# A change to a kernel

A Trainium2 kernel in raw Bass. Each change is traced through the code before it is run; then its result is given, and at the end why.

## The inputs

The reference program's inputs, by name, type and shape:

~~~text
L0_attn_x: float32 [2, 1024, 512]
L0_attn_log_decay: float32 [16]
L0_attn_Wq: float32 [512, 512]
L0_attn_Wk: float32 [512, 512]
L0_attn_Wv: float32 [512, 512]
L0_attn_Wo: float32 [512, 512]
L0_attn_Wg1: float32 [512, 32]
L0_attn_Wg2: float32 [32, 512]
L0_attn_norm_w: float32 [512]
L0_ffn_W1: float32 [2048, 512]
L0_ffn_W2: float32 [512, 2048]
L0_ffn_W3: float32 [2048, 512]
L1_attn_z: float32 [4, 512, 512]
L1_attn_W_bc: float32 [128, 512]
L1_attn_W_dt: float32 [512, 64]
L1_attn_b_dt: float32 [512]
L1_attn_A_log: float32 [512, 32]
L1_attn_D_param: float32 [512]
L1_ffn_w_gate_up: float32 [4096, 512]
L1_ffn_w_down: float32 [512, 2048]
~~~

## The kernel

This version passes the check below. Parts that the changes do not touch are left out, as marked.

~~~python
from contextlib import ExitStack
import concourse.bass as bass
from concourse import mybir
F32 = mybir.dt.float32
F32R = mybir.dt.float32r
BF16 = mybir.dt.bfloat16
I32 = mybir.dt.int32
ALU = mybir.AluOpType
ACT = mybir.ActivationFunctionType
P = 128
D = 512
KD = D // P
BATCH, SEQ = 2, 1024
TOK = BATCH * SEQ
TT = 512
NT = TOK // TT
TILES_PER_SEQ = SEQ // TT
HID = 2048
NH, HD = 16, 32
HPT = P // HD
CH = 128
CPT = TT // CH
NS = 32
RK = 64
EPS = 1e-5
LOG_EXP = "natural_log_exp_and_others"
HC = 4
NC = HID // P
UNITS = NC // HC
SW = 64
NSL = D // SW
E_DIFF, E_POS, E_MASK, E_REV = (i * P for i in range(4))
EW = E_REV + 1
C_ID, C_HEAD, C_HAD, C_SUM = (i * P for i in range(4))
C_EPS = 4 * P
CW = C_EPS + 1
SLOTS = 3
class Prog:
    def __init__(self, nc, ctx):
        self.nc, self.ctx = nc, ctx
    def sb(self, name, shape, dt=F32):
        return self.ctx.enter_context(self.nc.sbuf_tensor(name, shape, dt))
    def ps(self, name, shape, dt=F32):
        return self.ctx.enter_context(self.nc.psum_tensor(name, shape, dt))
    def sem(self, name):
        return self.nc.alloc_semaphore(name)
def tok(t):
    return slice(t * TT, (t + 1) * TT)
def three_passes(pe, out, w_hi, w_lo, x_hi, x_lo, first, last):
    pe.matmul(out, w_hi, x_hi, start=first, stop=False)
    pe.matmul(out, w_hi, x_lo, start=False, stop=False)
    return pe.matmul(out, w_lo, x_hi, start=False, stop=last)
def attention_phase(nc, x, en, cn, w13b, w13x, x_dram, aw_d, ld_tok, ld_feat, ld_cols, wg1_d, wg2_d, nw_d, w2n, w2h):
    with ExitStack() as ctx:
# ... lines 55 to 113 left out
        def by_piece(k, whole, count, piece):
            return (whole, count) if k == KD - 1 else (piece, k + 1)
        FIRST = (["q"] * KD + ["had0"] * 2 + ["k"] * KD + ["v"] * CPT + ["gate"] * KD + ["had1"] * 2
                 + ["kT"] * CPT)
        SECOND = (["q"] * KD + ["had0"] * 2 + ["norm"] * KD + ["k"] * KD + ["v"] * CPT + ["gate"] * KD
                  + ["had1"] * 2 + ["kT"] * CPT + ["wo"] * KD)
        NEXT = (["mp"] + ["q"] * 2 + ["mb"] + ["q"] * 2 + ["had0"] * 2 + ["vp"] + ["norm"] * KD + ["vb"] + ["k"] * KD
                + ["v"] * CPT + ["gate"] * KD + ["had1"] * 2 + ["kT"] * CPT + ["wo"] * KD)
        TAIL = ["norm"] * KD + ["wo"] * KD
        PER_ROUND = [FIRST, SECOND] + [NEXT] * (NT - 2) + [TAIL]
        ITEMS = sum(PER_ROUND, [])
        STAGES = NC.bit_length() - 1
        BF = 2 * STAGES
        assert STAGES % 2 == 0 and NSL == 2 * NT
        def by_dve(items):
            return sum(n in ("kT", "wo", "mb") for n in items)
        def taken(g):
            n = by_dve(ITEMS[:g + 1])
            return (s_dt, n) if by_dve(ITEMS[g:g + 1]) else (s_at, g + 1 - n)
        class Round:
            def __init__(self, t):
                self.t, self.prev, self.items = t, t - 1, PER_ROUND[t]
                self.first, self.tail, self.norms_x = t == 0, t == NT, self.items is NEXT
                self.base = sum(len(items) for items in PER_ROUND[:t])
            def at(self, name, m=0):
                return self.base + [i for i, n in enumerate(self.items) if n == name][m]
            def done(self, name, m=0):
                return self.at(name, m) + 1
            def bank(self, name, m=0):
                return proj[:, self.at(name, m) % 2]
            def out(self, name, m=0):
                return taken(self.at(name, m))
        ROUNDS = [Round(t) for t in range(NT + 1)]
        BLOCKS = 2 * NC
        def group(n):
            return range(SLOTS * n, min(SLOTS * n + SLOTS, BLOCKS))
        def beside_chunks(t):
            return group(3 * t - 2)
        def beside_k(t):
            return group(3 * t - 1)
        def beside_outputs(t):
            return group(3 * t)
        with nc.Block() as block:
            @block.sync
            def _(sp):
                def load_x(t):
                    sp.dma_start(x[:, :, t * TT:(t + 1) * TT], x_dram[:, :, t * TT:(t + 1) * TT]).then_inc(s_x[t], 16)
                def load_slice(j):
                    sp.dma_start(had[0][:, :, :].rearrange("p c d -> p (c d)"), w2n[:, j, :]).then_inc(s_w2, 16)
                def load_w(i):
                    if i >= 2:
                        sp.wait_ge(s_wl, i - 1)
                    sp.dma_start(raws[i % 2][:, :, :], aw_d[i]).then_inc(s_aw[i], 16)
# ... lines 167 to 183 left out
                def store_slice(j):
                    sp.wait_ge(s_had, 2 * j + 2)
                    sp.dma_start(w2h[:, :, j * SW:(j + 1) * SW], had[1][:, :, :]).then_inc(s_w2h, 16)
# ... lines 187 to 193 left out
                def store_blocks(blocks):
                    for i in blocks:
                        sp.wait_ge(s_bo, i + 1)
                        sp.dma_start(w13x[1, i // 2, i % 2], pre[:, i % SLOTS]).then_inc(s_bs[i % SLOTS], 16)
# ... lines 198 to 222 left out
                    def bank(name, m=0):
                        g = rd.at(name, m)
                        if g >= 2:
                            pe.wait_ge(*taken(g - 2))
                        return rd.bank(name, m)
# ... lines 228 to 237 left out
                    def mean_parts():
                        out = bank("mp")
                        pe.wait_ge(*ROUNDS[rd.prev].out("wo", KD - 1))
                        for k in range(KD):
                            mm = pe.matmul(out[k * HD:(k + 1) * HD, :], const[:, C_SUM:C_SUM + HD], x[:, k, tok(t - 2)],
                                           tile_position=(0, k * HD))
                        mm.then_inc(s_pj, 1)
# ... lines 245 to 251 left out
                    def sum_of_parts(name, parts):
                        out = bank(name)
                        pe.wait_ge(*rd.out(parts))
                        pe.matmul(out, const[:, C_SUM:C_SUM + P], part[:, :]).then_inc(s_pj, 1)
# ... lines 256 to 262 left out
                    def outputs():
                        for m in range(KD):
                            project("wo", 3, m, onh, onl, (lambda k: [(s_ol, KD * rd.prev + k + 1)]) if m == 0 else None)
# ... lines 266 to 379 left out
            def _(act):
                def weight_high(i):
                    act.wait_ge(s_aw[i], 16)
                    act.copy(aw_hi[:, i], raws[i % 2][:, :, :]).then_inc(s_wh, 1)
                def decays_of_features():
                    act.wait_ge(s_early, 48)
                    for m in range(KD):
                        act.activation(qdec[:, m, :], early[:, E_POS:E_POS + P], ACT.Exp,
                                       scale=ldf[:, m:m + 1]).then_inc(s_dexp, 1)
                    act.activation(cdec[:, :], ldf, ACT.Exp, scale=float(CH)).then_inc(s_dexp, 1)
                def decays_of_columns():
                    act.wait_ge(s_kd, 16)
                    act.activation(kdec[:, :], kdec[:, :], ACT.Exp,
                                   scale=early[:, E_REV:E_REV + 1]).then_inc(s_dexp, 1)
                def decays_of_heads(heads):
                    for j, m in heads:
                        h = m * HPT + j
                        act.activation(dmask[:, j, m, :], early[:, E_DIFF:E_DIFF + P], ACT.Exp,
                                       scale=ldt[:, h:h + 1]).then_inc(s_dexp, 1)
                def body(rd):
                    t = rd.t
                    def take(name, out, f, scale=1.0, ms=range(KD)):
                        for m in ms:
                            act.wait_ge(s_pj, rd.done(name, m))
                            act.activation(out[:, m, :], rd.bank(name, m), f, scale=scale).then_inc(s_at, 1)
                    def blocks_high(blocks):
                        for i in blocks:
                            act.wait_ge(s_bl[i % SLOTS], 16 * (i // SLOTS + 1))
                            act.copy(pre[:, i % SLOTS, 0].bitcast(F32R), pre[:, i % SLOTS, 1]).then_inc(s_bh, 1)
                    def take_parts(name):
                        act.wait_ge(s_pj, rd.done(name))
                        act.mul(part[:, :], rd.bank(name), float(HD) / D).then_inc(s_at, 1)
# ... lines 412 to 435 left out
                    def high_of_normed():
                        act.wait_ge(s_pj, rd.base if rd.tail else rd.done("v", CPT - 1))
                        for k in range(KD):
                            act.wait_ge(s_on, KD * rd.prev + k + 2)
                            act.copy(onh[:, k], on[:, k]).then_inc(s_oh, 1)
# ... lines 441 to 511 left out
                HEADS = [(j, m) for j in range(HPT) for m in range(KD)]
# ... lines 513 to 516 left out
                def blocks_low(blocks):
                    for i in blocks:
                        pool.wait_ge(s_bh, i + 1)
                        raw = pre[:, i % SLOTS, 1]
                        pool.tensor_tensor(raw.bitcast(F32R), raw, pre[:, i % SLOTS, 0], ALU.subtract).then_inc(s_bo, 1)
# ... lines 522 to 589 left out
                    def scale_x():
                        dve.wait_ge(s_lr, t - 1)
                        for k in range(KD):
                            xt = x[:, k, tok(t - 2)]
                            dve.tensor_tensor(xt, xt, lsq[:, 0], ALU.mult).then_inc(s_ln, 1)
                    def low_of_normed():
                        for k in range(KD):
                            dve.wait_ge(s_oh, KD * rd.prev + k + 1)
                            dve.tensor_tensor(onl[:, k], on[:, k], onh[:, k].bitcast(F32), ALU.subtract).then_inc(s_ol, 1)
                    def add_outputs():
                        for m in range(KD):
                            dve.wait_ge(s_pj, rd.done("wo", m))
                            xt = x[:, m, tok(rd.prev)]
                            dve.tensor_tensor(xt, xt, rd.bank("wo", m), ALU.add).then_inc(s_dt, 1)
# ... lines 604 to 628 left out
                        dve.wait_ge(s_ln, KD * (t - 1))
                    for c in range(CPT):
                        dve.wait_ge(s_pj, rd.done("kT", c))
                        dve.tensor_tensor(kd[:, c, :], rd.bank("kT", c), kdec[:, :], ALU.mult)\
                           .then_inc(s_dt, 1)
                    if not rd.first:
                        add_outputs()
                    dve.wait_ge(*rd.out("gate", KD - 1))
                    dve.wait_ge(s_st, (CPT + 1) * t + 1)
                    for c in range(CPT):
                        n = CPT * t + c
                        for j in range(HPT):
                            dve.wait_ge(s_sc, HPT * n + j + 1)
                            dve.tensor_tensor(pr[:, j], scores[:, j], dmask[:, j], ALU.mult).then_inc(s_pr, 1)
                        dve.wait_ge(s_u, n + 1)
                        for m in range(KD):
                            mm = dve.scalar_tensor_tensor(out=st[:, m], in0=st[:, m], scalar=cdec[:, m:m + 1],
                                                          in1=u_ps[:, m], op0=ALU.mult, op1=ALU.add)
                        mm.then_inc(s_st, 1)
                        dve.wait_ge(s_o, n + 1)
                        gated = sig[:, :, c * CH:(c + 1) * CH]
                        dve.scalar_tensor_tensor(out=gated, in0=gated, scalar=1.0, in1=o_ps[:, :, :],
                                                 op0=ALU.add, op1=ALU.mult).then_inc(s_og, 1)
                        dve.wait_ge(s_st, n + t + 2)
                for rd in ROUNDS:
                    body(rd)
QD = P // NS
QB = 32 // QD
JB = P // 32
SPO = JB * QB
NO = NT * KD
STEPS = NO * SPO
BY_POOL = JB - 1
NO_STEP = -10 ** 6
PIECES = 6 * HC
PER_PASS = UNITS * PIECES
CHUNKS = 2 * NT * NC
LAST_UNIT = 2 * NT * UNITS - 1
FIRST_TICK = -24
SCAN_TICK, SCAN_SPAN = 124, 530
LAST_TICK = 2 * NT * PER_PASS + 24
ALONE = (UNITS, LAST_UNIT + 1)
DOWN_PIECES = [(m, part) for m in range(KD) for part in range(HC // 2)]
PIECE_AT, GATE_END, UP_END, DOWN_END = {}, {}, {}, {}
def put(tick, kind, unit, which):
    PIECE_AT[tick] = kind, unit, which
    if kind == "down":
        if which[1] == HC // 2 - 1:
            DOWN_END[unit, which[0]] = tick
    elif which % 4 == 1:
        GATE_END[HC * unit + which // 4] = tick
    elif which % 4 == 3:
        UP_END[HC * unit + which // 4] = tick
for u_ in range(LAST_UNIT + 2):
    t_ = PIECES * u_
    if u_ in ALONE:
        down_at_ = list(range(2 * KD))
        order_ = sorted(DOWN_PIECES, key=lambda d: d[1])
    else:
        down_at_ = [4 * m + 2 + part for m, part in DOWN_PIECES]
        order_ = DOWN_PIECES
    if u_:
        for pos_, d_ in zip(down_at_, order_):
            put(t_ + pos_, "down", u_ - 1, d_)
    if u_ <= LAST_UNIT:
        for i_, pos_ in enumerate(pos for pos in range(PIECES) if pos not in down_at_):
            put(t_ + pos_, "gate_up", u_, i_)
ADD_TICK = {key: tick + (key[0] + 1 not in ALONE) for key, tick in DOWN_END.items()}
ADD_AT = {tick: key for key, tick in ADD_TICK.items()}
NORM_TILE = (2, 3, 0, 1, 0, 2, 3, 1, 0, 2, 1, 3, 2, 3)
NORM_SCRATCH = (1, 1, 0, 1, 1, 0, 1, 1, 0, 0, 1, 1, 0, 0)
PASSES_BEFORE_NORM = (0, 0, 1, 2, 2, 3, 4, 4, 5, 5, 6, 6, 7, 7)
NORM_WIDE = (2, 2, 2, 2, 1, 2, 2, 1, 1, 1, 1, 2, 2, 2)
NORM_BEFORE_FFN = (None, None, 0, 1, 4, 7, 9, 11)
NORM_AFTER_SCAN = NORM_BEFORE_FFN[NT:]
NORM_BEFORE_SCAN = (2, 3, 5, 6)
NORM_AT_END = (8, 10, 12, 13)
ZERO_MEAN = NORM_BEFORE_SCAN + NORM_AT_END
WITH_MEAN = [e for e in range(len(NORM_TILE)) if e not in ZERO_MEAN]
PASS_BEFORE = {e: p for es, first in ((NORM_BEFORE_SCAN, 0), (NORM_AT_END, NT)) for p, e in enumerate(es, first)}
MEAN_PARTS_TICK = {0: 9, 1: 16, 4: 269, 7: 449, 9: 537, 11: 662}
MEAN_TICK = {0: 9, 1: 16, 4: 273, 7: 453, 9: 541, 11: 662}
VAR_PARTS_TICK = (12, 19, 105, 210, 281, 306, 402, 461, 498, 549, 594, 665, 690, 777)
VAR_TICK = (12, 19, 105, 212, 283, 308, 404, 465, 500, 551, 596, 665, 692, 777)
SPLIT_TICK = (FIRST_TICK, 36, 163, 282, 374, 469, 556, 667)
RANK_TICK = (108, 216, 312, 408)
DT_TICK = ((110, 116, 118, 120), (221, 225, 229, 233), (317, 321, 325, 329), (413, 417, 421, 425))
STATES_TICK = ((112, 114), (234, 236), (330, 332), (426, 428))
SOFT_TICK = (((111, (0,)), (121, (1, 2, 3))), ((234, (0, 1, 2, 3)),), ((330, (0, 1, 2, 3)),), ((426, (0, 1, 2, 3)),))
PARTS_TICK = ((113, 129, 137, 145), (236, 244, 252, 260), (332, 340, 348, 356), (428, 435, 442, 449))
PARTS_STEPS = (0, 1, 2, 1, 3, 5, 6, 8)
PARTS_STEPS_FIRST = (0, 0, 1, 1, 1, 2, 3, 5)
PRE_TICK = tuple(8 + 22 * i for i in range(NC))
def at_tick(ticks):
    return {tick: i for i, tick in enumerate(ticks)}
def at_tick_by_m(ticks, step=None):
    return {tick + (0 if step is None else (PARTS_STEPS if t or m else PARTS_STEPS_FIRST)[step]): (t, m)
            for t, row in enumerate(ticks) for m, tick in enumerate(row)}
def stretch(start, width):
    return [start + k // width for k in range(KD)]
MEAN_PARTS_AT = {tick: e for e, tick in MEAN_PARTS_TICK.items()}
MEAN_AT = {tick: e for e, tick in MEAN_TICK.items()}
VAR_PARTS_AT, VAR_AT = at_tick(VAR_PARTS_TICK), at_tick(VAR_TICK)
CENTRE_AT, SQUARE_AT, SCALE_AT, FIRST_SQUARE = {}, {}, {}, {}
for e_, w_ in enumerate(NORM_WIDE):
    if e_ in ZERO_MEAN:
        squares_ = [ADD_TICK[PASS_BEFORE[e_] * UNITS + UNITS - 1, k] + 1 for k in range(KD)]
    else:
        squares_ = stretch(MEAN_TICK[e_] + 3 - w_ + (w_ == 1), w_)
        for k_, tick_ in enumerate(stretch(MEAN_TICK[e_] + 1, w_)):
            CENTRE_AT.setdefault(tick_, []).append((e_, k_))
    FIRST_SQUARE[e_] = squares_[0]
    for k_, tick_ in enumerate(squares_):
        SQUARE_AT.setdefault(tick_, []).append((e_, k_))
    for k_, tick_ in enumerate(stretch(VAR_TICK[e_] + 1, w_)):
        SCALE_AT.setdefault(tick_, []).append((e_, k_))
SCALE_TICK_END = {e: VAR_TICK[e] + 1 + (KD - 1) // w for e, w in enumerate(NORM_WIDE)}
SPLIT_AT = {b_ + k_: (p_, k_) for p_, b_ in enumerate(SPLIT_TICK) if p_ for k_ in range(KD)}
RANK_AT = at_tick(RANK_TICK)
RANK_COPY_AT = {tick + (t > 0): t for t, tick in enumerate(RANK_TICK)}
DT_AT = at_tick_by_m(DT_TICK)
STATES_AT = at_tick_by_m(STATES_TICK)
SIZE_AT, INPUT_AT, HIGH_AT, DELTA_STORE_AT, REST_AT, MID_AT, LOW_AT, PARTS_STORE_AT = (
    at_tick_by_m(PARTS_TICK, step) for step in range(8))
SOFT_AT = {tick: (t_, ms) for t_, row in enumerate(SOFT_TICK) for tick, ms in row}
PRE_AT = at_tick(PRE_TICK)
TANH_AT, HIDDEN_AT, H_SPLIT_AT = ({tick + n: idx for idx, tick in ends.items()}
                                  for ends, n in ((GATE_END, 1), (UP_END, 1), (UP_END, 2)))
W13_HIGH_AT = {UP_END[idx - 2] + 1: idx for idx in range(2, NC)}
RAW13_AT = {tick + 2: idx + 2 for tick, idx in W13_HIGH_AT.items() if idx + 2 < NC}
RAW13_AT.update({-8: 2, -2: 3})
W13_STORE_AT = {tick + 3: idx for tick, idx in W13_HIGH_AT.items()}
W13_STORE_AT.update({-8: 0, -2: 1})
W13_LOAD_AT = {}
W2_LOAD_AT = {}
for idx_ in range(NC, CHUNKS):
    for branch_, ends_ in enumerate((GATE_END, UP_END)):
        W13_LOAD_AT.setdefault(ends_[idx_ - 2] + 1, []).append((idx_, branch_))
for u_ in range(UNITS, LAST_UNIT + 1):
    for m_ in range(KD):
        W2_LOAD_AT.setdefault(DOWN_END[u_ - 1 - (u_ == UNITS), m_] + 1, []).append((u_, m_))
PARTS_BEFORE_NORM = [sum(low < FIRST_SQUARE[e] for low in LOW_AT) for e in range(len(NORM_TILE))]
EXP_TANH = "exp_and_others"
def bank_of(name, key):
    if name == "down":
        return key[1] if key[0] + 1 in ALONE else 0
    return 3 if name in ("mean_parts", "mean", "var_parts", "var") and key == NORM_AFTER_SCAN[-1] else 0
TURN, TURNS = {}, [0, 0, 0, 0]
for tick_ in range(FIRST_TICK, LAST_TICK):
    for name_, at_ in (("mean_parts", MEAN_PARTS_AT), ("mean", MEAN_AT), ("var_parts", VAR_PARTS_AT), ("var", VAR_AT), ("rank", RANK_AT), ("states", STATES_AT), ("dt", DT_AT)):
        if tick_ in at_:
            b_ = bank_of(name_, at_[tick_])
            TURN[name_, at_[tick_]] = TURNS[b_]
            TURNS[b_] += 1
    if tick_ in ADD_AT:
        b_ = bank_of("down", ADD_AT[tick_])
        TURN["down", ADD_AT[tick_]] = TURNS[b_]
        TURNS[b_] += 1
def step_at(tick):
    n = tick - SCAN_TICK
    if n < 0:
        return n
    if n >= SCAN_SPAN:
        return n - SCAN_SPAN + STEPS
    s = n * STEPS // SCAN_SPAN
    return s if n == 0 or (n - 1) * STEPS // SCAN_SPAN < s else NO_STEP
def tile_of(o):
    return o // KD
def place(s):
    o, q = divmod(s, SPO)
    return o, q // JB, q % JB
def column(s):
    o, q = divmod(s, SPO)
    return (o % KD) * SPO + q
def carried(s):
    return tile_of(s // SPO) % TILES_PER_SEQ > 0
def keeps(s):
    return tile_of(s // SPO) % TILES_PER_SEQ < TILES_PER_SEQ - 1
def pairs_kept(s):
    return sum(keeps(2 * i) for i in range(s // 2 + 1))
def by_dve(s):
    return s - s // JB
def spread_turn(s):
    quad, j = divmod(s, JB)
    if j == BY_POOL:
        return JB * quad - 3 if quad else 0
    return JB * quad + 2 + j - (quad == STEPS // JB - 1)
def trunk_phase(nc, x, w13a, w2a, w13x, w2b, sel_d, ysel_d, bsel_d, wall_d, wdt_d, fp_d, al_d, out):
    w2x = nc.dram_tensor("w2_split", (2, UNITS, KD, P, HC, 2, P), F32, kind="Internal").ap()
    parts_d = nc.dram_tensor("delta_x_parts", (NO, P, 3, TT), BF16, kind="Internal").ap()
    delta_d = nc.dram_tensor("delta", (NO, QB * QD, JB, TT), F32, kind="Internal").ap()
    ND, NU, NB, NH, NC_, NR, LAG = 2, 2, 2, 6, 7, 6, 4
    W13, RH = 2, 6
    with ExitStack() as ctx:
        p = Prog(nc, ctx)
        with ExitStack() as shared:
            q = Prog(nc, shared)
            soft_x = q.sb("soft_in_x_hi", [P, 2, KD, TT])
            delta_x = q.sb("delta_in_x_lo", [P, 2, KD, TT])
            w2_odd = q.sb("w2_odd_units", [P, KD, HC, 2, P], F32R)
            sg = q.sb("silu_in_h_lo", [P, RH, TT])
        xh = p.sb("x_hi", [P, 2, KD, TT], F32R)
        xl = p.sb("x_lo", [P, 2, KD, TT], F32R)
        hs = p.sb("h_states", [P, NH, TT])
        db = p.sb("d_b", [P, NB, TT])
        hl = p.sb("h_lo", [P, RH, TT], F32R)
        w13 = p.sb("w13", [P, W13, 2, 2, KD * P], F32R)
        w2 = p.sb("w2", [P, KD, HC, 2, P], F32R)
        hh = p.sb("h_hi", [P, RH, TT], F32R)
# ... lines 838 to 894 left out
        banks = [bank[:, :], da[:, 0], da[:, 1], uu[:, 0]]
        def bank_for(name, key):
            return banks[bank_of(name, key)]
        def taken(name, key):
            return s_bank[bank_of(name, key)], TURN[name, key] + 1
        def w2_of(unit):
            return w2_odd if unit < UNITS and unit % 2 else w2
        def layer_tile(unit):
            return divmod(unit // UNITS, NT)
        def squares_of(e):
            return soft_x[:, NORM_SCRATCH[e]]
        def soft_of(t):
            return soft_x[:, t % 2]
        def delta_of(t):
            return delta_x[:, t % 2]
        with nc.Block() as block:
            @block.sync
            def _(sp):
                def constants():
                    for place_, source in ((sel[:, :, :], sel_d), (ysel[:, :, :], ysel_d), (bsel[:, :], bsel_d),
                                           (wall[:, :, :], wall_d), (wdt[:, :], wdt_d), (feat[:, 0:2 * KD], fp_d),
                                           (a[:, :], al_d)):
                        sp.dma_start(place_, source).then_inc(s_const, 16)
                def raw13_load(idx):
                    if idx >= 2:
                        sp.wait_ge(s_lo13, idx - 1)
                    sp.dma_start(raw13[idx % 2], w13a[:, idx]).then_inc(s_raw13[idx % 2], 16)
                def raw2_load(idx):
                    if idx >= 2:
                        sp.wait_ge(s_lo2, idx - 1)
                    sp.dma_start(raw2[idx % 2], w2a[:, idx]).then_inc(s_raw2[idx % 2], 16)
                def w13_store(idx):
                    sp.wait_ge(s_lo13, idx + 1)
                    sp.dma_start(w13x[0, idx].rearrange("b p s t -> p b (s t)"),
                                 w13[:, idx % W13].bitcast(F32).rearrange("p b s t -> p b (s t)"))\
                      .then_inc(s_st13[idx % W13], 16)
                def w2_store(idx):
                    unit, c = divmod(idx, HC)
                    sp.wait_ge(s_lo2, idx + 1)
                    sp.dma_start(w2x[0, unit, :, :, c].rearrange("m p s t -> p m (s t)"),
                                 w2_of(unit)[:, :, c].bitcast(F32).rearrange("p m s t -> p m (s t)"))\
                      .then_inc(s_st2[unit], 16)
# ... lines 937 to 955 left out
                def pre_load(c):
                    if c:
                        sp.wait_ge(s_bo, c)
                    sp.dma_start(pre[:, 0], w2b[:, c]).then_inc(s_bl, 16)
                def pre_store(c):
                    sp.wait_ge(s_bo, c + 1)
                    sp.dma_start(w2x[1, c // HC, :, :, c % HC].rearrange("m p s t -> p m (s t)"),
                                 pre_hl.rearrange("p m s t -> p m (s t)")).then_inc(s_bs, 16)
                def delta_store(t, m):
                    n = KD * t + m
                    sp.wait_ge(s_de, n + 1)
                    sp.dma_start(delta_d[n].rearrange("d j t -> j d t"), delta_of(t)[:, m]).then_inc(s_ds, 16)
                def parts_store(t, m):
                    n = KD * t + m
                    sp.wait_ge(s_p3, n + 1)
                    sp.dma_start(parts_d[n], parts[:, :, :]).then_inc(s_wr, 16)
                    sp.wait_ge(s_ds, 16 * (n + 1))
# ... lines 973 to 987 left out
                def tile_out(e):
                    t = NORM_TILE[e]
                    for k in range(KD):
                        sp.wait_ge(s_x, KD * e + k + 1)
                        sp.dma_start(out[:, k, tok(t)], x[:, k, tok(t)]).then_inc(s_out, 16)
# ... lines 993 to 997 left out
                for tick in range(FIRST_TICK, LAST_TICK):
# ... lines 999 to 1021 left out
                    if s == -4:
                        for pair in range(NR // 2):
                            delta_load(pair)
                    if s >= 0 and s % 2 == 1 and s + NR - 1 < STEPS:
                        delta_load((s + NR - 1) // 2)
                    o, step = divmod(s, SPO)
# ... lines 1028 to 1034 left out
            def _(pe):
# ... lines 1036 to 1057 left out
                def down(unit, m, c):
                    idx = HC * unit + c
                    if c == 0:
                        if unit == LAST_UNIT:
                            pe.wait_ge(s_hs, STEPS)
                        pe.wait_ge(s_bank[bank_of("down", (unit, m))], TURN["down", (unit, m)])
                        if unit >= UNITS:
# ... lines 1065 to 1073 left out
                def ffn(tick, half):
                    if tick in PIECE_AT:
                        kind, unit, which = PIECE_AT[tick]
                        if kind == "down":
                            down(unit, which[0], 2 * which[1] + half)
                        else:
                            gate_up(unit, which, half)
                def mean_parts(e):
                    t = NORM_TILE[e]
                    pe.wait_ge(s_bank[bank_of("mean_parts", e)], TURN["mean_parts", e])
                    if e == 0:
                        pe.wait_ge(s_cm, 2)
                    if e in NORM_AFTER_SCAN:
                        pe.wait_ge(s_yo, KD * (t + 1))
                    for k in range(KD):
                        mm = pe.matmul(bank_for("mean_parts", e)[k * HD:(k + 1) * HD, :], ones[:, 0:HD], x[:, k, tok(t)],
                                       tile_position=(0, k * HD))
                    mm.then_inc(s_mp, 1)
                def mean_of(e):
                    pe.wait_ge(s_bank[bank_of("mean", e)], TURN["mean", e])
                    pe.matmul(bank_for("mean", e), ones[:, 0:P], mean[:, :]).then_inc(s_m, 1)
                def var_parts(e):
                    pe.wait_ge(s_bank[bank_of("var_parts", e)], TURN["var_parts", e])
                    for k in range(KD):
                        pe.wait_ge(s_q, KD * e + k + 1)
                        mm = pe.matmul(bank_for("var_parts", e)[k * HD:(k + 1) * HD, :], ones[:, 0:HD], squares_of(e)[:, k],
                                       tile_position=(0, k * HD))
                    mm.then_inc(s_vp, 1)
                def var_of(e):
                    pe.wait_ge(s_bank[bank_of("var", e)], TURN["var", e])
                    pe.matmul(bank_for("var", e), ones[:, 0:P], rstd[:, :]).then_inc(s_v, 1)
                def rank_of(t, half):
                    if half == 0:
                        pe.wait_ge(s_const, 112)
                        pe.wait_ge(s_bank[0], TURN["rank", t])
                    for k in range(2 * half, 2 * half + 2):
                        pe.wait_ge(s_x, KD * NORM_BEFORE_SCAN[t] + k + 1)
                        mm = pe.matmul(bank[:, :], wall[:, k, :], x[:, k, tok(t)], start=(k == 0), stop=(k == KD - 1))
                    if half:
                        mm.then_inc(s_rm, 1)
                def states_of(t, i):
                    pe.wait_ge(s_bank[0], TURN["states", (t, i)])
                    r = slice(RK + i * NS, RK + (i + 1) * NS)
                    pe.matmul(bank[:, :], bsel[r, :], rbc[r, :]).then_inc(s_bc, 1)
                def dt_of(t, m):
                    pe.wait_ge(s_bank[0], TURN["dt", (t, m)])
                    pe.matmul(bank[:, :], wdt[:, m * P:(m + 1) * P], rbc[0:RK, :]).then_inc(s_dt, 1)
                def bank_turn(tick, half):
                    if tick in MEAN_PARTS_AT and half == 0:
                        mean_parts(MEAN_PARTS_AT[tick])
                    if tick in MEAN_AT and half == (tick in MEAN_PARTS_AT):
                        mean_of(MEAN_AT[tick])
                    if tick in VAR_PARTS_AT and half == 0:
                        var_parts(VAR_PARTS_AT[tick])
                    if tick in VAR_AT and half == (tick in VAR_PARTS_AT):
                        var_of(VAR_AT[tick])
                    if tick in RANK_AT:
                        rank_of(RANK_AT[tick], half)
                    if tick in STATES_AT and half == 0:
                        states_of(*STATES_AT[tick])
                    if tick in DT_AT and half == 0:
                        dt_of(*DT_AT[tick])
                def spread_input(s):
                    o, r, j = place(s)
                    i = spread_turn(s)
                    if s % SPO in (BY_POOL, 0):
                        pe.wait_ge(s_ld[o % 2], 48 * (o // 2 + 1))
                    if i == 2:
                        pe.wait_ge(s_us, 1)
                    elif i == 3:
                        pe.wait_ge(s_us, 2)
                    elif i > 3:
                        quad, turn = divmod(i - NU - 2, JB)
                        if turn == BY_POOL and quad + 3 > STEPS // JB:
                            pe.wait_ge(s_db, by_dve(JB * quad + JB) + 1)
                        elif turn == BY_POOL:
                            pe.wait_ge(s_us, quad + 3)
                        else:
                            pe.wait_ge(s_db, by_dve(JB * quad + turn) + 1)
                    pe.matmul(uu[:, i % NU], sel[:, r, :], stk[:, o % 2, j]).then_inc(s_uu, 1)
                def sum_states(quad):
                    s = JB * quad
                    o, r, _ = place(s)
                    pe.wait_ge(s_hc, s + JB)
                    if r == 0 and o >= 1:
                        pe.wait_ge(s_yo, o)
                    for j in range(JB):
                        mm = pe.matmul(yb[j * 32:(j + 1) * 32, :], ysel[:, r, :], hc[:, (s + j) % NC_],
                                       start=(r == 0), stop=(r == QB - 1), skip_group_check=True,
                                       tile_position=(0, j * 32))
                    mm.then_inc(s_ys, 1)
                for tick in range(FIRST_TICK, LAST_TICK):
                    s = step_at(tick)
                    if s == -1:
                        spread_input(BY_POOL)
                        spread_input(JB + BY_POOL)
                    if 0 <= s + 1 < STEPS and (s + 1) % JB != BY_POOL:
                        spread_input(s + 1)
                    if 0 <= s and s % JB == 2 and s + 2 * JB + 1 < STEPS:
                        spread_input(s + 2 * JB + 1)
                    bank_turn(tick, 0)
                    ffn(tick, 0)
                    bank_turn(tick, 1)
                    if s >= LAG and (s - LAG) % JB == JB - 1 and s - LAG < STEPS:
                        sum_states((s - LAG) // JB)
                    ffn(tick, 1)
            @block.scalar
            def _(act):
                def a_neg():
                    act.wait_ge(s_const, 112)
                    act.activation(a[:, :], a[:, :], ACT.Exp).then_inc(s_a, 1)
                    act.wait_ge(s_a, 1)
                    act.mul(a[:, :], a[:, :], -1.0).then_inc(s_a, 1)
                def w13_high(idx):
                    act.wait_ge(s_raw13[idx % 2], 16 * (idx // 2 + 1))
                    if idx >= W13:
                        act.wait_ge(s_u, idx - W13 + 1)
                        act.wait_ge(s_st13[idx % W13], 16 * (idx // W13))
                    act.copy(w13[:, idx % W13, :, 0], raw13[idx % 2]).then_inc(s_hi13, 1)
                def w2_high(idx):
                    act.wait_ge(s_raw2[idx % 2], 16 * (idx // 2 + 1))
                    raw, mean_of_row = raw2[idx % 2].rearrange("p (m t) -> p m t", m=KD), wmean[:, idx % 2:idx % 2 + 1]
                    unit, c = divmod(idx, HC)
                    if unit >= 2:
                        act.wait_ge(s_y, KD * (unit - 1))
                        act.wait_ge(s_st2[unit - 2], 16 * HC)
                    act.activation(w2_of(unit)[:, :, c, 0], raw, ACT.Copy, scale=-1.0 / D, accum_out=mean_of_row)\
                       .then_inc(s_wm, 1)
                    act.wait_ge(s_wm, idx + 1)
                    act.activation(raw, raw, ACT.Identity, bias=mean_of_row).then_inc(s_wc, 1)
                    act.wait_ge(s_wc, idx + 1)
                    act.copy(w2_of(unit)[:, :, c, 0], raw).then_inc(s_hi2, 1)
                def pre_high(i):
                    act.wait_ge(s_bl, 16 * i + 16)
                    if i:
                        act.wait_ge(s_bs, 16 * i)
                    act.activation(pre_hl[:, :, 0], pre_raw, ACT.Copy, scale=-1.0 / D, accum_out=wmean[:, 2:3]).then_inc(s_bm, 1)
                    act.wait_ge(s_bm, i + 1)
                    act.activation(pre[:, 0], pre[:, 0], ACT.Identity, bias=wmean[:, 2:3]).then_inc(s_bc2, 1)
                    act.wait_ge(s_bc2, i + 1)
                    act.copy(pre_hl[:, :, 0].bitcast(F32R), pre_raw).then_inc(s_bh, 1)
                def tanh(idx):
                    act.wait_ge(s_g, idx + 1)
                    if idx >= RH:
                        act.wait_ge(s_y, KD * ((idx - RH) // HC + 1))
                    act.activation(sg[:, idx % RH], gate[:, :], ACT.Tanh, scale=0.5).then_inc(s_th, 1)
                def h_high(idx):
                    act.wait_ge(s_h, idx + 1)
                    act.copy(hh[:, idx % RH], sg[:, idx % RH]).then_inc(s_hh, 1)
                def mean_parts(e):
                    act.wait_ge(s_mp, WITH_MEAN.index(e) + 1)
                    if e:
                        act.wait_ge(s_x, KD * e)
                    act.mul(mean[:, :], bank_for("mean_parts", e), HD / D).then_inc(s_bank[bank_of("mean_parts", e)], 1)
                def mean_copy(e):
                    act.wait_ge(s_m, WITH_MEAN.index(e) + 1)
                    act.copy(mean[:, :], bank_for("mean", e)).then_inc(s_bank[bank_of("mean", e)], 1)
                def var_parts(e):
                    act.wait_ge(s_vp, e + 1)
                    if e:
                        act.wait_ge(s_x, KD * e)
                    act.mul(rstd[:, :], bank_for("var_parts", e), HD / D).then_inc(s_bank[bank_of("var_parts", e)], 1)
                def inverse_root(e):
                    act.preload_act_table_set(LOG_EXP)
                    act.wait_ge(s_v, e + 1)
                    act.activation(rstd[:, :], bank_for("var", e), ACT.Ln, bias=eps).then_inc(s_bank[bank_of("var", e)], 1)
                    act.wait_ge(*taken("var", e))
                    act.activation(rstd[:, :], rstd[:, :], ACT.Exp, scale=-0.5).then_inc(s_r, 1)
                    act.preload_act_table_set(EXP_TANH)
                def square(e, k):
                    if e in ZERO_MEAN:
                        act.wait_ge(*taken("down", (PASS_BEFORE[e] * UNITS + UNITS - 1, k)))
                    else:
                        act.wait_ge(s_c, KD * WITH_MEAN.index(e) + k + 1)
                    if k == 0 and e:
                        act.wait_ge(s_v, e)
                        act.wait_ge(s_u, NC * PASSES_BEFORE_NORM[e])
                        act.wait_ge(s_p3, PARTS_BEFORE_NORM[e])
                    act.activation(squares_of(e)[:, k], x[:, k, tok(NORM_TILE[e])], ACT.Square).then_inc(s_q, 1)
                def x_high(f, k):
                    if f >= 2:
                        act.wait_ge(s_x, KD * NORM_BEFORE_FFN[f] + k + 1)
                    if f >= 2 and k == 0:
                        act.wait_ge(s_u, NC * (f - 1))
                        if f < 2 + NT:
                            act.wait_ge(s_p3, KD * (f - 1))
                            act.wait_ge(s_ds, 16 * KD * (f - 1))
                    act.copy(xh[:, f % 2, k], x[:, k, tok(f % NT)]).then_inc(s_xh, 1)
                def rank_copy(t):
                    act.wait_ge(s_rm, t + 1)
                    act.copy(rbc[:, :], bank[:, :]).then_inc(s_bank[0], 1)
                def states_copy(t, i):
                    act.wait_ge(s_bc, 2 * t + i + 1)
                    if t >= 2:
                        act.wait_ge(s_hc, KD * SPO * (t - 1))
                    act.copy((brep, crep)[i][:, t % 2], bank[:, :]).then_inc(s_bank[0], 1)
                def dt_take(t, m):
                    act.wait_ge(s_dt, KD * t + m + 1)
                    if m == 0:
                        act.wait_ge(s_u, NC * (t + 1))
                    act.activation(soft_of(t)[:, m], bank[:, :], ACT.Abs, bias=bdt[:, m:m + 1]).then_inc(s_ab, 1)
                    act.activation(delta_of(t)[:, m], bank[:, :], ACT.Relu, bias=bdt[:, m:m + 1]).then_inc(s_bank[0], 1)
                def soft(t, ms):
                    n, part = KD * t + ms[-1] + 1, soft_of(t)[:, ms[0]:ms[-1] + 1]
                    act.wait_ge(s_ab, n)
                    act.activation(part, part, ACT.Exp, scale=-1.0).then_inc(s_ex, len(ms))
                    act.preload_act_table_set(LOG_EXP)
                    act.wait_ge(s_ex, n)
                    act.activation(part, part, ACT.Ln, bias=1.0).then_inc(s_so, len(ms))
                    act.preload_act_table_set(EXP_TANH)
                def part_high(t, m):
                    n = KD * t + m
                    act.wait_ge(s_du, n + 1)
                    if n:
                        act.wait_ge(s_wr, 16 * n)
                    act.copy(parts[:, 0], soft_of(t)[:, m]).then_inc(s_p0, 1)
                def part_mid(t, m):
                    act.wait_ge(s_p1, KD * t + m + 1)
                    act.copy(parts[:, 1], soft_of(t)[:, m]).then_inc(s_p2, 1)
                def decay(s):
                    pair = s // 2
                    if s % 2 == 0:
                        act.wait_ge(s_dr[pair % (NR // 2)], 16 * (pair // (NR // 2) + 1))
                    if s >= ND:
                        act.wait_ge(s_hs, s - ND + 1)
                    act.activation(da[:, s % ND], dring[:, s % NR], ACT.Exp,
                                   scale=a[:, column(s):column(s) + 1]).then_inc(s_da, 1)
                def copy_input(quad):
                    i = spread_turn(JB * quad + BY_POOL)
                    act.wait_ge(s_uu, i + 1)
                    if quad:
                        act.wait_ge(s_dp, quad)
                    act.copy(us[:, :], uu[:, i % NU]).then_inc(s_us, 1)
                def carry(s):
                    act.wait_ge(s_hs, s + 2)
                    act.copy(last[:, column(s):column(s) + 2], hs[:, s % NH:s % NH + 2, TT - 1]).then_inc(s_ca, 1)
                act.preload_act_table_set(EXP_TANH)
                for tick in range(FIRST_TICK, LAST_TICK):
                    s = step_at(tick)
                    if s == -1:
                        copy_input(0)
                        copy_input(1)
                    if 0 <= s < STEPS and s % JB == BY_POOL and s // JB + 2 < STEPS // JB:
                        copy_input(s // JB + 2)
                    if 0 <= s + 1 < STEPS:
                        decay(s + 1)
                    if tick in MEAN_PARTS_AT:
                        mean_parts(MEAN_PARTS_AT[tick])
                    if tick in MEAN_AT:
                        mean_copy(MEAN_AT[tick])
                    if tick in VAR_PARTS_AT:
                        var_parts(VAR_PARTS_AT[tick])
                    if tick in VAR_AT:
                        inverse_root(VAR_AT[tick])
                    if tick in RANK_COPY_AT:
                        rank_copy(RANK_COPY_AT[tick])
                    if tick in STATES_AT:
                        states_copy(*STATES_AT[tick])
                    if tick in DT_AT:
                        dt_take(*DT_AT[tick])
                    if tick in TANH_AT:
                        tanh(TANH_AT[tick])
                    if tick in H_SPLIT_AT:
                        h_high(H_SPLIT_AT[tick])
                    if s >= 4 and s % 2 == 0 and s - 4 < STEPS and keeps(s - 4):
                        carry(s - 4)
                    for e, k in SQUARE_AT.get(tick, ()):
                        square(e, k)
                    if tick in SPLIT_AT:
                        x_high(*SPLIT_AT[tick])
                    if tick == FIRST_TICK:
                        for k in range(KD):
                            x_high(0, k)
                        w13_high(0)
                        w13_high(1)
                    if tick == 9:
                        a_neg()
                    if tick in W13_HIGH_AT:
                        w13_high(W13_HIGH_AT[tick])
                    if (tick - 1) % 6 == 0 and 0 <= (tick - 1) // 6 < NC:
                        w2_high((tick - 1) // 6)
                    if tick in SOFT_AT:
                        soft(*SOFT_AT[tick])
                    if tick in HIGH_AT:
                        part_high(*HIGH_AT[tick])
                    if tick in MID_AT:
                        part_mid(*MID_AT[tick])
                    if tick - 3 in PRE_AT:
                        pre_high(PRE_AT[tick - 3])
            @block.vector
            def _(dve):
                def x_low_of_first():
                    for k in range(KD):
                        dve.wait_ge(s_xh, k + 1)
                        dve.tensor_tensor(xl[:, 0, k], x[:, k, tok(0)], xh[:, 0, k].bitcast(F32),
                                          ALU.subtract).then_inc(s_xl, 1)
                def w13_low_of_first():
                    dve.wait_ge(s_hi13, 1)
                    dve.tensor_tensor(w13[:, 0, :, 1], raw13[0], w13[:, 0, :, 0].bitcast(F32),
                                      ALU.subtract).then_inc(s_lo13, 1)
                def silu(idx):
                    dve.wait_ge(s_th, idx + 1)
                    dve.scalar_tensor_tensor(out=sg[:, idx % RH], in0=sg[:, idx % RH], scalar=1.0, in1=gate[:, :],
                                             op0=ALU.add, op1=ALU.mult).then_inc(s_sg, 1)
                def hidden(idx):
                    dve.wait_ge(s_sg, idx + 1)
                    dve.wait_ge(s_u, idx + 1)
                    dve.scalar_tensor_tensor(out=sg[:, idx % RH], in0=sg[:, idx % RH], scalar=0.5, in1=up[:, :],
                                             op0=ALU.mult, op1=ALU.mult).then_inc(s_h, 1)
                def add(unit, m):
                    xt = x[:, m, tok(layer_tile(unit)[1])]
                    dve.wait_ge(s_y, KD * unit + m + 1)
                    dve.tensor_tensor(xt, xt, bank_for("down", (unit, m)), ALU.add)\
                       .then_inc(s_bank[bank_of("down", (unit, m))], 1)
                def centre(e, k):
                    xt = x[:, k, tok(NORM_TILE[e])]
                    if k == 0:
                        dve.wait_ge(*taken("mean", e))
                    dve.tensor_tensor(xt, xt, mean[:, :], ALU.subtract).then_inc(s_c, 1)
                def scale(e, k):
                    xt = x[:, k, tok(NORM_TILE[e])]
                    if k == 0:
                        dve.wait_ge(s_r, e + 1)
                    dve.tensor_tensor(xt, xt, rstd[:, :], ALU.mult).then_inc(s_x, 1)
                def step_size(t, m):
                    dve.wait_ge(s_so, KD * t + m + 1)
                    dve.wait_ge(*taken("dt", (t, m)))
                    dve.tensor_tensor(delta_of(t)[:, m], delta_of(t)[:, m], soft_of(t)[:, m], ALU.add).then_inc(s_de, 1)
                def step_input(t, m):
                    dve.wait_ge(s_de, KD * t + m + 1)
                    dve.tensor_tensor(soft_of(t)[:, m], delta_of(t)[:, m], x[:, m, tok(t)], ALU.mult).then_inc(s_du, 1)
                def inject(s):
                    i = spread_turn(s)
                    if s % (KD * SPO) == 0:
                        dve.wait_ge(*taken("states", (s // (KD * SPO), 0)))
                    dve.wait_ge(s_uu, i + 1)
                    if by_dve(s) >= NB:
                        dve.wait_ge(s_hs, s - 1 if s % JB else s - 2)
                    dve.tensor_tensor(db[:, by_dve(s) % NB], uu[:, i % NU], brep[:, tile_of(s // SPO) % 2],
                                      ALU.mult).then_inc(s_db, 1)
                def scan(s):
                    dve.wait_ge(s_da, s + 1)
                    if s % JB == BY_POOL:
                        dve.wait_ge(s_dp, s // JB + 1)
                        data = dp[:, (s // JB) % 2]
                    else:
                        dve.wait_ge(s_db, by_dve(s) + 1)
                        data = db[:, by_dve(s) % NB]
                    if s >= NH:
                        dve.wait_ge(s_hc, s - NH + 1)
                        if keeps(s - NH):
# ... lines 1425 to 1444 left out
                for tick in range(FIRST_TICK, LAST_TICK):
                    s = step_at(tick)
                    if 0 <= s < STEPS:
                        scan(s)
                    if 0 <= s + 1 < STEPS and (s + 1) % JB != BY_POOL:
                        inject(s + 1)
                    if tick in TANH_AT:
                        silu(TANH_AT[tick])
                    if tick in HIDDEN_AT:
                        hidden(HIDDEN_AT[tick])
                    if tick in ADD_AT:
                        add(*ADD_AT[tick])
                    if SPO <= s < STEPS and s % SPO == LAG + 1 or s == STEPS + LAG:
                        leave(s // SPO - 1)
                    for e, k in CENTRE_AT.get(tick, ()):
# ... lines 1460 to 1470 left out
            def _(pool):
                def w13_low(idx):
                    pool.wait_ge(s_hi13, idx + 1)
                    if idx == 1:
                        pool.wait_ge(s_lo13, 1)
                    pool.tensor_tensor(w13[:, idx % W13, :, 1], raw13[idx % 2], w13[:, idx % W13, :, 0].bitcast(F32),
                                       ALU.subtract).then_inc(s_lo13, 1)
                def w2_low(idx):
                    pool.wait_ge(s_hi2, idx + 1)
                    unit, c = divmod(idx, HC)
                    pool.tensor_tensor(w2_of(unit)[:, :, c, 1], raw2[idx % 2].rearrange("p (m t) -> p m t", m=KD),
                                       w2_of(unit)[:, :, c, 0].bitcast(F32), ALU.subtract).then_inc(s_lo2, 1)
                def pre_low(i):
                    pool.wait_ge(s_bh, i + 1)
                    pool.tensor_tensor(pre_hl[:, :, 1].bitcast(F32R), pre_raw, pre_hl[:, :, 0], ALU.subtract).then_inc(s_bo, 1)
                def h_low(idx):
                    pool.wait_ge(s_hh, idx + 1)
                    pool.tensor_tensor(hl[:, idx % RH], sg[:, idx % RH], hh[:, idx % RH].bitcast(F32),
                                       ALU.subtract).then_inc(s_hl, 1)
# ... lines 1490 to 1495 left out
                def part_rest(t, m):
                    rest = soft_of(t)[:, m]
                    pool.wait_ge(s_p0, KD * t + m + 1)
                    pool.tensor_tensor(rest, rest, parts[:, 0], ALU.subtract).then_inc(s_p1, 1)
                def part_low(t, m):
                    pool.wait_ge(s_p2, KD * t + m + 1)
                    pool.tensor_tensor(parts[:, 2], soft_of(t)[:, m], parts[:, 1], ALU.subtract).then_inc(s_p3, 1)
# ... lines 1503 to 1518 left out
                for tick in range(FIRST_TICK, LAST_TICK):
                    s = step_at(tick)
                    if s == -1:
                        inject(0)
                        inject(1)
                    if 0 <= s - 1 < STEPS:
                        times_c(s - 1)
                    if s >= JB and s % JB == 0 and s // JB + 1 < STEPS // JB:
                        inject(s // JB + 1)
                    if tick in H_SPLIT_AT:
                        h_low(H_SPLIT_AT[tick])
                    if tick in SPLIT_AT:
                        x_low(*SPLIT_AT[tick])
# ... lines 1532 to 1543 left out
def program(nc, x_d, en, cn, w2n, aw, ld_tok, ld_feat, ld_cols, wg1_d, wg2_d, nw_d, w13a, sel_d, ysel_d, bsel_d,
            wall_d, wdt_d, fp_d, al_d, w13b, w2b, out):
    w13x = nc.dram_tensor("w13_split", (2, NC, 2, P, 2, KD * P), F32, kind="Internal").ap()
    w2h = nc.dram_tensor("w2_hadamard", (P, HID // P, D), F32, kind="Internal").ap()
# ... lines 1548 to 1552 left out
def kernel(**inputs):
# ... lines 1554 to 1557 left out
    def rows(w):
        return np.ascontiguousarray(w.reshape(w.shape[0] // P, P, w.shape[1]).transpose(1, 0, 2))
    def chunked(w1t, w3t):
        both = np.stack([rows(w1t), rows(w3t)], axis=1).reshape(P, 2, KD, NC, P)
        return np.ascontiguousarray(both.transpose(0, 3, 1, 2, 4)).reshape(P, NC, 2, D)
    n = {k: np.asarray(v) for k, v in inputs.items()}
    f = np.float32
    i = np.arange(P)
# ... lines 1566 to 1591 left out
    arrays = {
# ... lines 1593 to 1602 left out
        "wg2": np.tile(n["L0_attn_Wg2"], (KD, 1)),
# ... lines 1604 to 1616 left out
    args = [nc.dram_tensor(f"in_{k}", a.shape, mybir.dt.from_np(a.dtype), kind="ExternalInput").ap()
            for k, a in arrays.items()]
    out = nc.dram_tensor("out_t", (P, KD, TOK), F32, kind="ExternalOutput").ap()
    program(nc, *args, out)
    r = run_bass_kernel_spmd(nc, [{f"in_{k}": a for k, a in arrays.items()}], core_ids=[0])
    got = r.results[0]["out_t"]
    return np.ascontiguousarray(got.transpose(2, 1, 0)).reshape(BATCH, SEQ, D)
~~~

## The check

Each version is built for the chip and then run in the instruction-level simulator with its race detector on. The run must end, and the outputs must be finite and agree with the reference within bounds. A version can fail by a data race, a semaphore race, a deadlock, NaN or inf, wrong values, a read of memory that it has not written, or a refusal by the build. The simulator fills memory that was never written with NaN and refuses most reads of bytes that still belong to an earlier tile.

## Change 1, to the kernel above

~~~diff
--- before.py
+++ after.py
@@ -713,7 +713,7 @@
 SPLIT_TICK = (FIRST_TICK, 36, 163, 282, 374, 469, 556, 667)
 RANK_TICK = (108, 216, 312, 408)
 DT_TICK = ((110, 116, 118, 120), (221, 225, 229, 233), (317, 321, 325, 329), (413, 417, 421, 425))
-STATES_TICK = ((112, 114), (234, 236), (330, 332), (426, 428))
+STATES_TICK = ((112, 114), (235, 237), (331, 333), (427, 429))
 SOFT_TICK = (((111, (0,)), (121, (1, 2, 3))), ((234, (0, 1, 2, 3)),), ((330, (0, 1, 2, 3)),), ((426, (0, 1, 2, 3)),))
 PARTS_TICK = ((113, 129, 137, 145), (236, 244, 252, 260), (332, 340, 348, 356), (428, 435, 442, 449))
 PARTS_STEPS = (0, 1, 2, 1, 3, 5, 6, 8)
@@ -747,6 +747,7 @@
 RANK_AT = at_tick(RANK_TICK)
 RANK_COPY_AT = {tick + (t > 0): t for t, tick in enumerate(RANK_TICK)}
 DT_AT = at_tick_by_m(DT_TICK)
+DT_TAKE_AT = {tick + (key[0] > 0): key for tick, key in DT_AT.items()}
 STATES_AT = at_tick_by_m(STATES_TICK)
 SIZE_AT, INPUT_AT, HIGH_AT, DELTA_STORE_AT, REST_AT, MID_AT, LOW_AT, PARTS_STORE_AT = (
     at_tick_by_m(PARTS_TICK, step) for step in range(8))
@@ -1167,12 +1168,13 @@
                     if s == -1:
                         spread_input(BY_POOL)
                         spread_input(JB + BY_POOL)
-                    if 0 <= s + 1 < STEPS and (s + 1) % JB != BY_POOL:
-                        spread_input(s + 1)
-                    if 0 <= s and s % JB == 2 and s + 2 * JB + 1 < STEPS:
-                        spread_input(s + 2 * JB + 1)
+                        spread_input(0)
                     bank_turn(tick, 0)
                     ffn(tick, 0)
+                    if -1 <= s < STEPS - 2 and (s + 2) % JB != BY_POOL:
+                        spread_input(s + 2)
+                    if s >= -1 and (s + 1) % JB == 2 and s + 2 * JB + 2 < STEPS:
+                        spread_input(s + 2 * JB + 2)
                     bank_turn(tick, 1)
                     if s >= LAG and (s - LAG) % JB == JB - 1 and s - LAG < STEPS:
                         sum_states((s - LAG) // JB)
@@ -1317,6 +1319,10 @@
                         copy_input(s // JB + 2)
                     if 0 <= s + 1 < STEPS:
                         decay(s + 1)
+                    if tick in TANH_AT:
+                        tanh(TANH_AT[tick])
+                    if tick in H_SPLIT_AT:
+                        h_high(H_SPLIT_AT[tick])
                     if tick in MEAN_PARTS_AT:
                         mean_parts(MEAN_PARTS_AT[tick])
                     if tick in MEAN_AT:
@@ -1329,12 +1335,8 @@
                         rank_copy(RANK_COPY_AT[tick])
                     if tick in STATES_AT:
                         states_copy(*STATES_AT[tick])
-                    if tick in DT_AT:
-                        dt_take(*DT_AT[tick])
-                    if tick in TANH_AT:
-                        tanh(TANH_AT[tick])
-                    if tick in H_SPLIT_AT:
-                        h_high(H_SPLIT_AT[tick])
+                    if tick in DT_TAKE_AT:
+                        dt_take(*DT_TAKE_AT[tick])
                     if s >= 4 and s % 2 == 0 and s - 4 < STEPS and keeps(s - 4):
                         carry(s - 4)
                     for e, k in SQUARE_AT.get(tick, ()):
~~~

### Trace

1. The hunks, in order.
   - `STATES_TICK` rows t = 1..3 each move one tick later: 235/237, 331/333, 427/429. This touches PSUM `bank`, `s_bank[0]`, `s_bc`, `brep`/`crep` and the table `TURN`.
   - The new `DT_TAKE_AT` maps each `dt` take to its tick, plus 1 for t > 0.
   - PE: `spread_input(0)` goes into the s == -1 block. `spread_input(s + 2)` and `spread_input(s + 2*JB + 2)` now stand after `ffn(tick, 0)`. This touches `uu`, `stk`, `s_uu`, and waits on `s_us`, `s_db`, `s_ld`.
   - ACT: `tanh` and `h_high` move ahead of `mean_parts`. This touches `sg`, `hh`, `s_th`, `s_hh`.
   - ACT: `dt_take` reads from `DT_TAKE_AT`. This touches `soft_x`, `delta_x`, `s_ab`, `s_bank[0]`.

2. Constants: QD = 4, QB = 8, JB = 4, SPO = 32, NO = 16, STEPS = 512, PIECES = 24. The scan covers ticks 124 to 653. Because 512 < 530, every step is met exactly once and some ticks give NO_STEP. s = -1 occurs only at tick 123. NO_STEP fails both `-1 <= s` and `s >= -1`.

3. Does the new code issue the same spreads in the same order?
   - Old: 3, 7, 0 (s=-1), 1 (s=0), 2 (s=1), 11 (s=2), 4 (s=3), 5, 6, 15.
   - New: 3, 7, 0, 1 (s=-1), 2 (s=0), 11 (s=1, since (1+1)%4 == 2), 4 (s=2), 5 (s=3), 6 (s=4), 15 (s=5).
   - The order is identical. `spread_turn` gives 0,1,2,3,4,5,6,7,8,9, so the slots `i % NU` and the `s_uu` counts match the issue order.
   - At the end, step 511 goes at s = 501 (i = 505), 504/505/506 take i = 506/507/508, and 508/509/510 take i = 509/510/511, the last at s = 508. The bound `s < STEPS - 2` admits s = 509, whose step 511 is a pool step and is skipped. Nothing is lost or doubled.

4. Can a spread one step earlier wait on work that lies behind it? `spread_input` waits for the consumer of turn i-2.
   - i=2 waits `s_us` 1 and i=3 waits `s_us` 2. Both copies are issued by ACT at s=-1, and `copy_input(1)` needs `s_uu` 2, which steps 3 and 7 gave already, plus `s_dp` 1 from Pool's `inject(0)` at s=-1.
   - i=4 (s=0) waits `s_db` 1: DVE `inject(0)` at s=-1.
   - i=5 (s=1) waits `s_db` 2: `inject(1)` at s=0.
   - i=6 (s=2) waits `s_db` 3: `inject(2)` at s=1.
   - i=7 (s=3) waits `s_us` 3: `copy_input(2)`, ACT at s=3. This is the tight one, in the same tick. That copy is first in ACT's tick; it needs `s_uu` >= 6 (issued at s=1) and `s_dp` 2 (Pool at s=-1).
   - A middle quad, i=4q+7, waits `s_us` q+3. `copy_input(q+2)` runs at s=4q+3 and needs `s_dp` q+2, which is Pool's `inject(q+1)` at s=4q. No cycle.
   - Last: i=507 at s=503 waits `s_us` 128, copied at ACT s=503. i=508 waits `inject(504)` at s=503. i=511 at s=508 waits `by_dve(508)+1`, from DVE at s=507. All lie at an earlier or same-tick earlier place.

5. Is `uu` still protected against overwriting? The waits inside `spread_input` are unchanged and name exactly the reader of turn i-2, so a PE write into a `uu` bank follows its DVE or ACT reader at any issue time. `uu[:, 0]` is also bank 3. Its `down` turns end with the add at tick 103 or start at 771, and the norm use starts at tick 662 behind `s_yo`. The first spreads stay at tick 123.

6. Does `stk` arrive in time? Step 32o+3 is now spread at 32o-7 instead of 32o-6, still behind `s_ld[o % 2] >= 48*(o//2+1)`. The wait makes lateness a delay. For o=4 that is s=121, tick 250, after the parts store at 236+8=244. The body of `stack_load` is left out; its `s_uu` meaning is not altered, since order and counts are the same.

7. Does the spread ahead of `sum_states` close a loop through `hc`? At s=4q+7 PE first waits for ACT's copy of the same step, which needs Pool only up to step 4q+4. The slot that `sum_states(q)` frees is next written by `times_c(4q+7)`, which Pool runs at step 4q+8. No loop.

8. Bank 0 turns. `down` matmuls in ordinary units sit at tick mod 24 = 2,3 / 6,7 / 10,11 / 14,15, with adds at 4, 8, 12, 16. The new states ticks are 19 and 21 mod 24, clear of both. No MEAN, VAR or RANK tick equals 235, 237, 331, 333, 427 or 429. TURN order stays dt, states, down, as PE issues them.

9. Late takes: ticks 222, 226, 230, 234 and likewise 318..330, 414..426. At 222 PE starts `down` m=1 and blocks on `s_bank[0]` until ACT's take of that tick. Could anything ahead of that take need PE's tick 222?
   - `tanh` needs `s_g` from GATE_END, one tick earlier.
   - `h_high` needs `s_h` of the previous DVE tick.
   - `copy_input` needs a spread two steps back; `decay` needs earlier scans.
   - A mean, variance, rank or states take in the same ACT tick would be fatal. With states at the old 234, `states_copy` would stand before `dt_take(1,3)`; the new 235 removes that. The rank copies are at 217, 313, 409. None coincides.

10. Consumers of the late take. `soft(1, ...)` at 234 stands after `dt_take(1,3)` in ACT's tick body and waits `s_ab`. `step_size(1,0)` at 236 waits `s_so` and `taken("dt", ...)`. t=0 takes are unmoved, so soft at 111 and 121 still follow 110 and 116..120. Overlaid buffers: `x_high(3)` at 282 waits `s_p3` 8 and `s_ds`, and norm 4's squares wait `s_p3` by PARTS_BEFORE_NORM, which is unchanged.

11. Readers of the later states. `inject(128)` on DVE runs at s=127, tick 256, and waits `taken("states", (1,0))`, set at tick 235. `states_copy(2, ...)` waits `s_hc` 128 at tick 331, where the step is 199; t=3 waits 256 at tick 427, step 292. Both are satisfiable.

12. `tanh` earlier: its slot wait `s_y` for idx = 4u+6 falls at position 18 of unit u+1, after that unit's `down` end at 15. Activation tables: `inverse_root` and `soft` each end with `preload_act_table_set(EXP_TANH)`, so a moved Tanh still finds its set.

13. Weighing: no fault is found. The riskiest new access is PE's write of `uu` for turn 4q+7 in the same tick as ACT's copy, closed by `pe.wait_ge(s_us, quad + 3)` with `copy_input` first in ACT's tick. Next comes the `down` against a late `dt_take`, closed by the `TURN` wait. Remaining doubt lies in the left-out `stack_load`, `gate_up` and `times_c`. The forecast is a pass.

Verdict before the run: it passes the check (chance of passing: 88 in 100).

### Result

The version passed the check. It also gave the right result on a Trainium2 chip.

## Why change 1 passed

A near version deadlocked:

~~~text
DeadlockException: Deadlock detected!
simulate(): machine quiescent with 14 timeline(s) still parked — deadlock:
  Core 0: ACT waits for PE, PE waits for ACT.
  Core 0: ACT is stuck at I-13907 (TensorCopy, kernel.py:1271): prep_states_mm (Sem223) is 2 and must be >= 3. PE I-7391 (Matmult, kernel.py:1118) would add 1, but PE is stuck at it; 5 more instructions would add to it.
  Core 0: PE is stuck at I-7391 (Matmult, kernel.py:1118): bank_taken0 (Sem177) is 56 and must be >= 57. ACT I-13907 (TensorCopy, kernel.py:1271) would add 1, but ACT is stuck at it; 129 more instructions would add to it.
[cut]
~~~

From that version to this one:

~~~diff
--- before.py
+++ after.py
@@ -714,5 +714,5 @@
 RANK_TICK = (108, 216, 312, 408)
 DT_TICK = ((110, 116, 118, 120), (221, 225, 229, 233), (317, 321, 325, 329), (413, 417, 421, 425))
-STATES_TICK = ((112, 114), (234, 236), (330, 332), (426, 428))
+STATES_TICK = ((112, 114), (235, 237), (331, 333), (427, 429))
 SOFT_TICK = (((111, (0,)), (121, (1, 2, 3))), ((234, (0, 1, 2, 3)),), ((330, (0, 1, 2, 3)),), ((426, (0, 1, 2, 3)),))
 PARTS_TICK = ((113, 129, 137, 145), (236, 244, 252, 260), (332, 340, 348, 356), (428, 435, 442, 449))
~~~

The shift of the dt takes could most easily have closed a loop between PE and ACT over `bank`. `DT_TAKE_AT` moves `dt_take(1, 3)` from tick 233 to 234, and in ACT's tick body `states_copy` stands before `dt_take`. PE's `states_of(1, 0)` first waits `s_bank[0]` for its turn, which comes just after that dt turn.

The near version kept the states at 234. There ACT waits at `act.wait_ge(s_bc, 2 * t + i + 1)`, value 3, with `dt_take(1, 3)` queued behind it. PE waits for bank turn 57. Counting `TURN` from the printed tables gives 57 turns of bank 0 before `states_of(1, 0)`, the last being `dt_of(1, 3)`. The message agrees: `prep_states_mm` is 2 and must be 3, and `bank_taken0` is 56 and must be 57. It names only the blocked pair; the missing increment is likely among its "129 more instructions".

`STATES_TICK` with 235, 331 and 427 puts the first states copy of each of the tiles 1 to 3 one tick after the last dt take at 234, 330 and 426. The rule comes from the code: each engine's queue is in order, so the take that frees a bank must be queued before any wait that needs the bank's next matmul.

The trace in hindsight. The forecast was right. Step 9 decided it: "With states at the old 234, `states_copy` would stand before `dt_take(1,3)`; the new 235 removes that" is exactly the near version's deadlock. Step 8 had placed the new states ticks clear of the `down` turns.

Recounted and correct: the spread order and turns, the waits up to i=511, the `hc` reuse, ticks 250 and 256, steps 199 and 292. Tick 331 itself gives NO_STEP; step 199 is met at tick 330, which leaves step 11's conclusion as it is.

Step 13 ranked the `uu` copy as riskiest and left the states order out of its weighing, though step 9 had closed it. Steps 6, 7 and 12 leaned partly on left-out `stack_load`, `times_c` and `gate_up`; the clean run settles those doubts for the simulator, and the correct result on the chip adds to it.

To carry over. When a bank's take is moved later on the draining engine, check every tick it lands in: no copy placed ahead of it in that tick's body may wait for a matmul that needs the bank turn this take frees.
